# A change to a kernel

A Trainium2 kernel in raw Bass. Each change is traced through the code before it is run; then its result is given, and at the end why.

## The inputs

From the reference program:

~~~python
kernel_name = 'mk_vit_tower_d2_tok_img256_r4_a0c09e'
~~~

The reference program's inputs, by name, type and shape:

~~~text
x: float32 [8, 3, 128, 128]
L0_tok_Wp: float32 [768, 64]
L0_tok_bp: float32 [64]
L0_tok_W1: float32 [2, 64]
L0_tok_b1: float32 [64]
L0_tok_W2: float32 [64, 64]
L0_tok_b2: float32 [64]
L0_attn_Wq: float32 [512, 64]
L0_attn_Wk: float32 [64, 64]
L0_attn_Wv: float32 [64, 64]
L0_attn_Wo: float32 [64, 512]
L0_ffn_attention_mask: float32 [8, 1, 1, 1024]
L0_ffn_wr: float32 [64, 1]
L0_ffn_br: float32 [1]
L0_ffn_w1: float32 [64, 256]
L0_ffn_b1: float32 [256]
L0_ffn_w2: float32 [256, 64]
L0_ffn_b2: float32 [64]
L1_attn_edge_index: int32 [2, 16384]
L1_attn_edge_attr: float32 [16384, 3]
L1_attn_Wq: float32 [64, 64]
L1_attn_bq: float32 [64]
L1_attn_Wk: float32 [64, 64]
L1_attn_bk: float32 [64]
L1_attn_Wv: float32 [64, 64]
L1_attn_bv: float32 [64]
L1_attn_Wo: float32 [64, 64]
L1_attn_bo: float32 [64]
L1_attn_We: float32 [3, 8]
L1_attn_be: float32 [8]
L1_ffn_router_w: float32 [8, 64]
L1_ffn_w1: float32 [8, 64, 64]
L1_ffn_b1: float32 [8, 64]
L1_ffn_w2: float32 [8, 64, 64]
L1_ffn_b2: float32 [8, 64]
~~~

## The kernel

This version passes the check below. Parts that the changes do not touch are left out, as marked.

~~~python
import numpy as np
import concourse.bass as bass
from concourse import mybir
from contextlib import ExitStack
P = 128
BATCH, CH, SIDE, PATCH = 8, 3, 128, 16
NP = SIDE // PATCH
TOK = NP * NP
D = 64
HEADS = 8
HD = D // HEADS
EXPERTS = 8
HID = 4 * D
KX = CH * PATCH * PATCH // P
SC0 = 1.0 / float(np.sqrt(np.float32(8)))
SC0_INV = float(np.nextafter(np.float32(1) / np.float32(SC0), np.float32(4)))
FIELDS = {
    "wp": [("Wp", P, KX * D)],
    "pos": [("posW2", D + 2, D), ("posW1", 3, D), ("grid", 3, P)],
    "ident": [("ident", P, P), ("col_idx", P, 1), ("row_pow", P, 2)],
    "attn0": [("Wq0", P, 4 * D), ("Wk0", P, D), ("WoT", P, 4 * D)],
    "both": [("WvT", D, 2 * D), ("w1f", D, HID), ("wr", D, 1), ("Wq1", D, 2 * P), ("Wk1", D, 2 * P), ("Wv1", D, D)],
# ... lines 23 to 30 left out
TWICE = ("both", "expert")
def width(group):
    return sum(n for _, _, n in FIELDS[group])
def vit_tower(nc, I, packs, out):
# ... lines 35 to 38 left out
    ALU = mybir.AluOpType
    ACT = mybir.ActivationFunctionType
    X = mybir.AxisListType.X
    NT = BATCH * TOK
    SLOTS = NT // P
    HALF = NT // 2
    EDGES = I["L1_attn_edge_index"].shape[1]
    ROWE = EDGES // P
    KSEL = max(1, TOK // 2) - 1
    EPS = 1e-5
    WARM = 12
    EXPO = 127
    ABSENT = D * EXPO
    ctx = ExitStack()
    with ctx:
        def sb(name, shape, dt=fp32):
            return ctx.enter_context(nc.sbuf_tensor(name, shape, dt))
        def sem(name):
            return ctx.enter_context(nc.semaphore(name))
        pack = {g: sb(f"pack_{g}", [P, width(g)]) for g in FIELDS}
# ... lines 59 to 65 left out
        posW2, posW1, grid = at["posW2"], at["posW1"], at["grid"]
        ident = at["ident"]
# ... lines 68 to 70 left out
        w1f, b2f, ones_row, wr, br, b1f = at["w1f"], at["b2f"], at["ones_row"], at["wr"], at["br"], at["b1f"]
        w2f = at["w2f"].rearrange("p (k d) -> p k d", d=D)
        eye2, earlier = at["eye2"], at["earlier"]
        WqP = at["Wq1"].rearrange("d (g n) -> d g n", g=2)
        WkP = at["Wk1"].rearrange("d (g n) -> d g n", g=2)
        Wv1, Wo1, bv_rep, bo_rep, WeB, bq1, bk1 = (at[n] for n in ("Wv1", "Wo1", "bv_rep", "bo_rep", "We", "bq1", "bk1"))
        rwT, b2e, b1e = at["rwT"], at["b2e"], at["b1e"]
        w1e = at["w1e"].rearrange("d (e f) -> d e f", f=D)
        w2e = at["w2e"].rearrange("p (q d) -> p q d", d=D)
# ... lines 80 to 88 left out
        centre = sb("centre", [P, P])
        eps = sb("eps", [P, 1])
        bq_scaled = sb("bq_scaled", [P, 2])
        G = sb("G", [P, HEADS, D])
        ids = sb("ids", [P, ROWE], i32)
# ... lines 94 to 105 left out
        hT = [sb(f"hT{i}", [P, HALF]) for i in range(3)]
        sq = [sb(f"sq{i}", [P, HALF]) for i in range(4)]
        lv = [sb(f"lv{i}", [P, HALF]) for i in range(4)]
        rs = [sb(f"rs{i}", [P, HALF]) for i in range(4)]
        xC = [sb(f"xC{i}", [P, HALF]) for i in range(4)]
        xS = sb("xS", [P, HALF])
        resT = sb("resT", [P, HALF])
        resT3 = sb("resT3", [P, HALF])
        row_sum = sb("row_sum", [D, 2])
        Wo1c = sb("Wo1c", [D, D])
        bo1c = sb("bo1c", [1, D])
        wB = sb("wB", [P, 4, TOK])
        gateB = sb("gateB", [P, HALF])
        yG = sb("yG", [P, HALF])
        q0 = sb("q0", [P, 2, 4, HALF])
# ... lines 121 to 123 left out
        h4 = sb("h4", [P, SLOTS, D])
# ... lines 125 to 138 left out
        ET = sb("ET", [P, SLOTS, 4, P])
        rden = sb("rden", [P, SLOTS, HEADS])
        ctxn = sb("ctxn", [P, SLOTS, D])
        ctxT = sb("ctxT", [D, NT])
# ... lines 143 to 151 left out
        comb = sb("comb", [P, SLOTS, EXPERTS])
        combT = sb("combT", [EXPERTS, NT])
        part = sb("part", [P, SLOTS, EXPERTS])
        comb3 = sb("comb3", [P, SLOTS, 3, EXPERTS], bf16)
        comb3T = sb("comb3T", [3 * EXPERTS, NT], bf16)
        ge = sb("ge", [P, 4, NT])
        gs = sb("gs", [P, 4, NT])
        psum = ctx.enter_context(nc.psum_tensor("psum", [P, 8, 512], fp32))
        B = [psum[:, i, :] for i in range(8)]
        in_ids, in_wp, in_pos, in_ident, in_attn0, in_both, in_mid, in_expert, in_moe = (
            sem(f"in_{n}") for n in ("ids", "wp", "pos", "ident", "attn0", "both", "mid", "expert", "moe"))
        in_x = [sem(f"in_x{i}") for i in range(2)]
        in_attr, out_done = sem("in_attr"), sem("out_done")
        s_warm, const_edge, const_l1, const_moe = (sem(n) for n in ("warm_ready", "const_edge", "const_l1", "const_moe"))
        s_blk, s_centre = sem("mean64_ready"), sem("centre_ready")
        s_posh, s_posh_ev, s_g, s_g_ev, s_bq = sem("posh_ps"), sem("posh_ready"), sem("g_ps"), sem("g_ready"), sem("bq_scaled")
# ... lines 168 to 172 left out
        s_h, s_hc, s_sq, s_var, s_lv, s_rs, s_x = (sem("h_ready"), sem("centred_ps"), sem("square_ready"), sem("variance_ps"),
                                                   sem("log_ready"), sem("scale_ready"), sem("x_ready"))
# ... lines 175 to 181 left out
        s_wr, s_hid, s_gelu, s_y = sem("weights_ps"), sem("hid_ps"), sem("gelu_ready"), sem("ffn_ps")
        s_cmp, s_rank, s_gate, s_yg, s_res = (sem("ahead_ready"), sem("rank_ps"), sem("gate_ready"), sem("gated_ready"),
                                              sem("residual_ready"))
        s_h2, s_woc = sem("h2_ready"), sem("wo1_centred")
        s_vec = sem("vector_step")
        s_q1, s_q1_ev, s_k1, s_k1_ev = sem("q1_ps"), sem("q1_ready"), sem("k1_ps"), sem("k1_ready")
        s_v1, s_v1_ev = sem("v1_ps"), sem("v1_ready")
        s_sc1, s_mx1, s_sub1, s_exp1 = sem("scores1_ps"), sem("max1_done"), sem("shifted1"), sem("exp1_done")
# ... lines 190 to 192 left out
        s_lg, s_lgd, s_lgt, s_comb = sem("logits_ps"), sem("logit_gap"), sem("logit_tanh"), sem("comb_ready")
        s_eh, s_eg, s_cr, s_gs = sem("expert_hid_ps"), sem("expert_gelu"), sem("comb_rep_ps"), sem("expert_scaled")
        s_bar = sem("bar_ready")
        s_ct, s_ct_ev, s_fin, s_out_v, s_out_a = sem("combT_ps"), sem("combT_ready"), sem("moe_ps"), sem("out_dve"), sem("out_act")
        s_c3, s_c3_ev = sem("comb3T_ps"), sem("comb3T_ready")
        C3 = B[3][0:3 * EXPERTS, 0:NT // 2].bitcast(bf16)
        block = ctx.enter_context(nc.Block())
        def bc(ap, axis, n):
            u = ap.unsqueeze(axis)
            shape = list(u.shape)
            shape[axis] = n
            return u.broadcast_to(shape)
        @block.sync
        def _(sp):
            def load(dst, src, s):
                sp.dma_start(dst, src).then_inc(s, 16)
            load(Xt[:, :, 0:4, :], packs["x"][:, :, 0:4, :], in_x[0])
            load(Xt[:, :, 4:6, :], packs["x"][:, :, 4:6, :], in_x[1])
            load(pack["attn0"][:, :], packs["attn0"], in_attn0)
            for c in range(2):
                load(pack["both"][c * D:(c + 1) * D, :], packs["both"][0:D, :], in_both)
            load(pack["mid"][:, :], packs["mid"], in_mid)
            for c in range(2):
                load(pack["expert"][c * D:(c + 1) * D, :], packs["expert"][0:D, :], in_expert)
            load(pack["moe"][:, :], packs["moe"], in_moe)
            out_v = out.rearrange("(c s b) t d -> c (b t) s d", c=2, s=2)
            sp.wait_ge(s_out_a, 1)
            sp.dma_start(out_v[0], h4[:, 0:2, :]).then_inc(out_done, 16)
            sp.wait_ge(s_out_v, 1)
            sp.dma_start(out_v[1], h4[:, 2:4, :]).then_inc(out_done, 16)
            sp.wait_ge(out_done, 32)
        @block.gpsimd
        def _(pool):
            gp = nc.gpsimd
            gp.iota(iota16[:, :, :], [[1, 16], [0, P]], base=0, channel_multiplier=0,
                    allow_small_or_imprecise_dtypes=True).then_inc(const_edge, 1)
            gp.memset(mean64[:, :], 0.0).then_inc(s_blk, 1)
            pool.wait_ge(s_blk, 1)
            for c in range(2):
                half = slice(c * D, (c + 1) * D)
                gp.memset(mean64[half, half], 1.0 / D).then_inc(s_blk, 1)
                pool.wait_ge(s_blk, c + 2)
            gp.memset(eps[:, :], EPS).then_inc(s_blk, 1)
            pool.wait_ge(in_ident, 16)
            gp.tensor_copy(row_pow[:, :], row_pow_f).then_inc(const_edge, 1)
            gp.tensor_copy(ident_h[:, :], ident).then_inc(const_moe, 1)
            gp.memset(ones_h[:, :], 1.0).then_inc(const_l1, 1)
            gp.memset(biasP[:, :, :], 0.0).then_inc(const_l1, 1)
            gp.memset(attr[:, :], 1.0).then_inc(const_l1, 1)
            gp.memset(vB[:, :, :, :], 0.0).then_inc(const_l1, 1)
            pool.wait_ge(const_l1, 4)
            for u in range(2):
                gp.memset(vB[u * TOK:(u + 1) * TOK, :, :, u * (HD + 1) + HD:u * (HD + 1) + HD + 1], 1.0).then_inc(const_l1, 1)
                pool.wait_ge(const_l1, 5 + u)
            def scaled_Wo(s):
                pool.wait_ge(s_rinv, s + 1)
                for u in ((0, 1), (0,), (0,), (1,))[s]:
                    gp.tensor_tensor(WoS[:, s, 4 * u:4 * u + 4, :].rearrange("p (b n) d -> p b n d", b=2),
                                     bc(WoT[:, 2 * u:2 * u + 2, :], 1, 2),
                                     bc(top0[:, 2, s, 4 * u:4 * u + 4].rearrange("p (b n) -> p b n", b=2), 3, D),
                                     ALU.mult).then_inc(s_wos, 1)
            scaled_Wo(0)
            scaled_Wo(1)
            scaled_Wo(2)
            scaled_Wo(3)
            pool.wait_ge(s_edge, 1)
            gp.indirect_dma_start(out=attr[:, 0:3], out_offset=None, in_=I["L1_attn_edge_attr"],
                                  in_offset=bass.IndirectOffsetOnAxis(ap=edge_u[:, 0:1], axis=0)).then_inc(in_attr, 16)
            pool.wait_ge(in_mid, 16)
            gp.tensor_scalar(gate_bar[:, :], earlier, -2e-38, None, ALU.mult).then_inc(s_gbar, 1)
            pool.wait_ge(s_h, 2)
            pool.wait_ge(s_x, 2)
            gp.tensor_tensor(resT[:, :], hT[1][:, :], xC[1][:, :], ALU.add).then_inc(s_res, 1)
            pool.wait_ge(in_moe, 16)
            gp.tensor_copy(sel3[:, :, :].rearrange("k q m -> k (q m)"), at["sel3"]).then_inc(const_moe, 1)
            gp.tensor_scalar(bar[:, :, :], earlier8, -2e-38, None, ALU.mult).then_inc(s_bar, 1)
            pool.wait_ge(s_yg, 1)
            pool.wait_ge(s_res, 1)
            gp.tensor_tensor(hT[2][:, :], resT[:, :], yG[:, :], ALU.add).then_inc(s_h2, 1)
            pool.wait_ge(s_x, 4)
            pool.wait_ge(s_h2, 1)
            gp.tensor_tensor(resT3[:, :], hT[2][:, :], xC[3][:, :], ALU.add).then_inc(s_res3, 1)
        @block.scalar
        def _(act):
            sc = nc.scalar
            act.dma_start(pack["pos"][0:D + 2, :], packs["pos"][0:D + 2, :]).then_inc(in_pos, 16)
            act.dma_start(pack["wp"][:, :], packs["wp"]).then_inc(in_wp, 16)
            act.dma_start(ids[:, :], I["L1_attn_edge_index"][1, :].rearrange("(p e) -> p e", p=P)).then_inc(in_ids, 16)
            act.dma_start(pack["ident"][:, :], packs["ident"]).then_inc(in_ident, 16)
            sc.preload_act_table_set("natural_log_exp_and_others")
            def deviation(k):
                HC, V = ((B[1], B[2]), (B[7], B[0]), (B[0], B[1]), (B[6], B[1]))[k]
                act.wait_ge(s_hc, k + 1)
                sc.activation(sq[k][:, :], HC[:, 0:HALF], ACT.Square).then_inc(s_sq, 1)
                act.wait_ge(s_blk, 4)
                act.wait_ge(s_var, k + 1)
                sc.activation(lv[k][:, :], V[:, 0:HALF], ACT.Ln, bias=eps[:, 0:1]).then_inc(s_lv, 1)
                act.wait_ge(s_lv, k + 1)
                sc.activation(rs[k][:, :], lv[k][:, :], ACT.Exp, scale=-0.5).then_inc(s_rs, 1)
            act.wait_ge(s_posh, 1)
            sc.activation(posh[0:D, :], B[4][0:D, 0:P], ACT.Relu).then_inc(s_posh_ev, 1)
            act.wait_ge(s_emb, 1)
# ... lines 295 to 302 left out
            def mixed(s):
                act.wait_ge(s_m0, s + 1)
                sc.activation(M0[:, s, :], B[2 * s][:, 0:D], ACT.Copy).then_inc(s_m0_ev, 1)
# ... lines 306 to 337 left out
            def exp1(s):
                act.wait_ge(s_sub1, s + 1)
                sc.activation(E1[:, s, :, :], E1[:, s, :, :], ACT.Exp).then_inc(s_exp1, 1)
            def et_copy(s):
                act.wait_ge(s_et, s + 1)
                bank = B[2 + s % 2]
                sc.activation(ET[:, s, :, :].rearrange("p q n -> p (q n)"), bank[:, :], ACT.Copy).then_inc(s_et_ev_a, 1)
# ... lines 345 to 358 left out
            for q in range(4):
# ... lines 360 to 364 left out
                sc.activation(ge[:, q, :].rearrange("p (c t) -> p c t", c=2), psum[:, first:first + 2, at_:at_ + HALF],
                              ACT.Gelu, bias=b1e[:, q:q + 1]).then_inc(s_eg, 1)
            act.wait_ge(s_ct, 1)
            sc.activation(combT[:, :], B[1][0:EXPERTS, :], ACT.Copy).then_inc(s_ct_ev, 1)
            act.wait_ge(s_fin, 1)
            sc.activation(h4[:, 0:2, :].rearrange("p s d -> p (s d)"), B[4][:, 0:P], ACT.Copy).then_inc(s_out_a, 1)
        @block.vector
        def _(dve):
            ve = nc.vector
            step = [0]
            def link(ins):
                step[0] += 1
                ins.then_inc(s_vec, 1)
                dve.wait_ge(s_vec, step[0])
# ... lines 379 to 388 left out
            def hot(k):
                ve.tensor_tensor(onehot[:, 16 * k:16 * k + 16, :], bc(idb[:, k, :], 1, 16), iota16[:, :, :],
                                 ALU.is_equal).then_inc(s_hot, 1)
            hot(0)
            dve.wait_ge(in_ident, 16)
            dve.wait_ge(s_blk, 3)
            ve.tensor_tensor(centre[:, :], ident, mean64[:, :], ALU.subtract).then_inc(s_centre, 1)
            hot(1)
            hot(2)
            hot(3)
            def normal(k):
                HC = (B[1], B[7], B[0], B[6])[k]
                dve.wait_ge(s_hc, k + 1)
                dve.wait_ge(s_rs, k + 1)
                ve.tensor_tensor(xC[k][:, :], HC[:, 0:HALF], rs[k][:, :], ALU.mult).then_inc(s_x, 1)
            dve.wait_ge(s_g, 1)
            ve.tensor_copy(G[:, 0:HEADS:2, :], B[6][:, 0:256].rearrange("p (q c) -> p q c", c=D)).then_inc(s_g_ev, 1)
# ... lines 406 to 416 left out
            def softmax0_max(s):
                S = psum[:, 2 * s:2 * s + 2, 0:HALF].rearrange("p m (q t) -> p m q t", t=TOK)
                dve.wait_ge(s_sc0, s + 1)
                ve.tensor_reduce(top0[:, 0, s, :].rearrange("p (m q) -> p m q", m=2), S, X, ALU.max,
                                 negate=True).then_inc(s_mx0, 1)
            def softmax0_sum(s):
                dve.wait_ge(s_exp0, s + 1)
                ve.tensor_reduce(top0[:, 1, s, :], E0[:, s, :, :], X, ALU.add).then_inc(s_sum0, 1)
                dve.wait_ge(s_sum0, s + 1)
                ve.reciprocal(top0[:, 2, s, :], top0[:, 1, s, :]).then_inc(s_rinv, 1)
# ... lines 427 to 457 left out
            dve.wait_ge(in_mid, 16)
            ve.tensor_reduce(row_sum[:, 0:1], Wo1, X, ALU.add).then_inc(s_woc, 1)
            ve.tensor_reduce(row_sum[0:1, 1:2], bo_rep[0:1, :], X, ALU.add).then_inc(s_woc, 1)
            dve.wait_ge(s_woc, 2)
            ve.scalar_tensor_tensor(Wo1c[:, :], row_sum[:, 0:1].broadcast_to([D, D]), -1.0 / D, Wo1, ALU.mult, ALU.add).then_inc(s_woc, 1)
            ve.scalar_tensor_tensor(bo1c[:, :], row_sum[0:1, 1:2].broadcast_to([1, D]), -1.0 / D, bo_rep[0:1, :], ALU.mult,
                                    ALU.add).then_inc(s_woc, 1)
            normal(1)
            dve.wait_ge(s_wr, 1)
            dve.wait_ge(in_mid, 16)
            W = B[4][:, 0:HALF].rearrange("p (b n) -> p b n", n=TOK)
# ... lines 469 to 471 left out
            dve.wait_ge(s_gbar, 1)
            ve.tensor_tensor(ahead_h[:, :, :], gap[:, :, :], bc(gate_bar[:, :], 1, 4), ALU.is_gt).then_inc(s_cmp, 1)
            link(ve.tensor_scalar(wB[:, :, :].rearrange("p b n -> p (b n)"), B[4][:, 0:HALF], br, None, ALU.add))
            dve.wait_ge(s_rank, 1)
            ve.scalar_tensor_tensor(gateB[:, :], B[5][:, 0:HALF], float(TOK - 1 - KSEL), wB[:, :, :].rearrange("p b n -> p (b n)"),
                                    ALU.is_gt, ALU.mult).then_inc(s_gate, 1)
            dve.wait_ge(s_gate, 1)
            dve.wait_ge(s_y, 1)
            ve.tensor_tensor(yG[:, :], B[6][:, 0:HALF], gateB[:, :], ALU.mult).then_inc(s_yg, 1)
            dve.wait_ge(s_attrT, 1)
            ve.tensor_copy(attrT[:, :], B[7][0:4, 0:TOK]).then_inc(s_attrT_ev, 1)
            dve.wait_ge(s_eb, 1)
            dve.wait_ge(const_l1, 2)
            ve.tensor_scalar(biasP[:, :, :].rearrange("j g (h k) -> j g h k", h=4)[:, :, :, HD:HD + 1].rearrange("j g h k -> j g (h k)"),
                             B[7][0:TOK, D:D + HEADS].rearrange("j (g h) -> j g h", g=2), edge[:, 1:2], None, ALU.mult).then_inc(s_biasP, 1)
            normal(2)
            dve.wait_ge(s_kb, 1)
            for g in range(2):
                ins = ve.tensor_scalar(kbias[:, g, :], B[7][:, g * TOK:(g + 1) * TOK], bk1[:, g:g + 1],
                                       None, ALU.add)
            ins.then_inc(s_kb_ev, 1)
            dve.wait_ge(s_kb_ev, 1)
            for c in range(2):
                dve.wait_ge(s_k1, c + 3)
                if c == 1:
# ... lines 497 to 505 left out
            def softmax1_shift(s):
                c, j = s // 2, s % 2
                S = psum[:, 4 * c:4 * c + 4, j * P:(j + 1) * P].rearrange("p q (g t) -> p q g t", t=TOK)
                top = top1[:, s, :].rearrange("p (q g) -> p q g", g=2)
                dve.wait_ge(s_sc1, c + 1)
                ve.tensor_reduce(top, S, X, ALU.max).then_inc(s_mx1, 1)
                dve.wait_ge(s_mx1, s + 1)
                ve.tensor_tensor(E1[:, s, :, :].rearrange("p (q g) t -> p q g t", g=2), S, bc(top, 3, TOK),
                                 ALU.subtract).then_inc(s_sub1, 1)
# ... lines 515 to 526 left out
            for c in range(2):
                sl = slice(2 * c, 2 * c + 2)
                C = (B[4], B[5])[c][:, 0:2 * HEADS * (HD + 1)].rearrange("p (s q k) -> p s q k", s=2, k=HD + 1)
# ... lines 530 to 532 left out
                    ins = ve.tensor_tensor(ctxn[:, sl, 32 * g:32 * g + 32].rearrange("p s (q k) -> p s q k", k=HD),
                                           C[:, :, g:HEADS:2, 0:HD], bc(rden[:, sl, g:HEADS:2], 3, HD), ALU.mult)
                ins.then_inc(s_ctx, 1)
            normal(3)
            dve.wait_ge(s_lg, 1)
            link(ve.tensor_copy(lg[:, :, :].rearrange("p (c j) e -> p c (j e)", c=2), psum[:, 2:4, 0:2 * EXPERTS]))
            dve.wait_ge(in_moe, 16)
# ... lines 540 to 550 left out
            ve.scalar_tensor_tensor(lgd[:, :, :], lg[:, :, :], 2.0, bc(esum[:, :], 2, EXPERTS), ALU.mult,
                                    ALU.subtract).then_inc(s_lgd, 1)
            link(ve.tensor_scalar(mhalf[:, :, :].rearrange("p s e -> p (s e)"), erank[:, :], 2.0, 0.5, ALU.is_lt, ALU.mult))
            dve.wait_ge(s_lgt, 1)
            ve.scalar_tensor_tensor(comb[:, :, :], lgt[:, :, :], 1.0, mhalf[:, :, :], ALU.add, ALU.mult).then_inc(s_comb, 1)
            ve.scalar_tensor_tensor(comb3[:, :, 0, :], lgt[:, :, :], 1.0, mhalf[:, :, :], ALU.add, ALU.mult).then_inc(s_comb, 1)
            dve.wait_ge(s_comb, 2)
            link(ve.tensor_tensor(comb3[:, :, 1, :], comb[:, :, :], comb3[:, :, 0, :], ALU.subtract))
            link(ve.tensor_tensor(part[:, :, :], comb3[:, :, 0, :], comb3[:, :, 1, :], ALU.add))
            ve.tensor_tensor(comb3[:, :, 2, :], comb[:, :, :], part[:, :, :], ALU.subtract).then_inc(s_comb, 1)
            dve.wait_ge(s_c3, 1)
            ve.tensor_copy(comb3T[:, :], C3[:, :]).then_inc(s_c3_ev, 1)
            for q in range(4):
                dve.wait_ge(s_eg, q + 1)
                dve.wait_ge(s_cr, q + 1)
                for half in (slice(0, NT),) if q < 3 else (slice(0, HALF), slice(HALF, NT)):
                    ve.tensor_tensor(gs[:, q, half], ge[:, q, half], (B[2], B[0], B[1], B[3])[q][:, half],
                                     ALU.mult).then_inc(s_gs, 1)
            dve.wait_ge(s_fin, 2)
            ve.tensor_copy(h4[:, 2:4, :].rearrange("p s d -> p (s d)"), B[5][:, 0:P]).then_inc(s_out_v, 1)
        @block.tensor
        def _(pe):
            mm = nc.tensor.matmul
            rows = [slice(c * D, (c + 1) * D) for c in range(2)]
            def tr(o, i, n):
                return nc.tensor.transpose(o, i, ident[0:n, 0:n])
            def keep_clock(bank, n):
                for _ in range(n):
                    mm(B[bank][:, :], lhsT=warm[:, 0:P], rhs=warm[:, :], start=True, stop=True)
            pe.wait_ge(s_warm, 1)
            keep_clock(1, WARM - 3)
            pe.wait_ge(in_pos, 16)
            mm(B[4][0:D, 0:P], lhsT=posW1, rhs=grid, start=True, stop=True).then_inc(s_posh, 1)
            keep_clock(1, 4)
            pe.wait_ge(in_wp, 16)
            pe.wait_ge(in_x[0], 16)
            for q in range(4):
                for c in range(2):
                    mm(B[0][rows[c], 0:HALF], lhsT=Wp[:, q, :], rhs=Xt[:, c, q, :], start=(q == 0), stop=False)
            pe.wait_ge(s_posh_ev, 1)
            pe.wait_ge(s_warm, 2)
            for c in range(2):
                mm(B[0][rows[c], 0:HALF], lhsT=posW2, rhs=bc(posh[:, :], 1, 2), start=False, stop=False)
# ... lines 594 to 598 left out
            def last_rows(k):
                pe.wait_ge(s_hot, k + 1)
                pe.wait_ge(const_edge, 2)
                for j in range(16 * k, 16 * k + 16):
                    ins = mm(B[0][:, 2 * j:2 * j + 2], lhsT=onehot[:, j, :], rhs=row_pow[:, :], start=True, stop=True)
                ins.then_inc(s_expo, 1)
# ... lines 605 to 651 left out
            def shift0(s):
                pe.wait_ge(s_mx0, s + 1)
                for m in range(2):
                    ins = mm(B[2 * s + m][:, 0:HALF], lhsT=ident, rhs=bc(top0[:, 0, s, 4 * m:4 * m + 4], 2, TOK),
                             start=False, stop=True, skip_group_check=True)
                ins.then_inc(s_sub0, 1)
            def mix0(s):
                c, j = s // 2, s % 2
                pe.wait_ge(s_exp0, s + 1)
                pe.wait_ge(s_wos, s + 2)
                if s == 1:
                    pe.wait_ge(s_wosa, 1)
                elif s >= 2:
                    pe.wait_ge(s_wosd, s - 1)
                for q in range(4):
                    for b in range(2):
                        i = 4 * (q // 2) + 2 * b + q % 2
                        ins = mm(B[2 * s][rows[b], 0:D], lhsT=E0[:, s, i, :], rhs=WoS[:, s, i, :],
                                 start=(q == 0), stop=(q == 3))
                ins.then_inc(s_m0, 1)
            def out0(s):
                c, j = s // 2, s % 2
                pe.wait_ge(s_m0_ev, s + 1)
                pe.wait_ge(s_v0_ev, 1)
                pe.wait_ge(s_exp0, 3)
                for b in range(2):
                    tok = slice((2 * j + b) * TOK, (2 * j + b + 1) * TOK)
                    ins = mm(B[1 + 4 * b][rows[c], j * TOK:(j + 1) * TOK], lhsT=M0[rows[b], s, :], rhs=v0[rows[b], c, tok],
                             start=True, stop=True)
                ins.then_inc(s_o0, 1)
# ... lines 682 to 692 left out
            keep_clock(0, 3)
            mix0(0)
            pe.wait_ge(s_exp0, 2)
            keep_clock(2, 2)
            mix0(1)
            out0(0)
            mix0(2)
            out0(1)
            mix0(3)
            out0(2)
            pe.wait_ge(s_key, 1)
            tr(B[3][0:TOK, 0:P], last[:, 0, :], P).then_inc(s_keyT, 1)
            out0(3)
            keep_clock(2, 2)
            pe.wait_ge(s_h, 2)
            mm(B[7][:, 0:HALF], lhsT=centre[:, :], rhs=hT[1][:, :], start=True, stop=True).then_inc(s_hc, 1)
            keep_clock(2, 2)
            pe.wait_ge(s_sq, 2)
            mm(B[0][:, 0:HALF], lhsT=mean64[:, :], rhs=sq[1][:, :], start=True, stop=True).then_inc(s_var, 1)
            pe.wait_ge(in_mid, 16)
            for c in range(2):
                mm(B[6][rows[c], 0:HALF], lhsT=b2f, rhs=bc(ones_row, 1, 2), start=True, stop=False)
            keep_clock(2, 3)
            pe.wait_ge(s_edge, 1)
            pe.wait_ge(s_x, 2)
            for c in range(2):
                ins = mm(B[4][rows[c], 0:HALF], lhsT=wr[rows[c], :].broadcast_to([D, D]), rhs=xC[1][rows[c], :],
                         start=True, stop=True)
            ins.then_inc(s_wr, 1)
            for k in range(2):
                for c in range(2):
                    ins = mm(B[2 * k + c][:, 0:HALF], lhsT=w1f[rows[c], k * P:(k + 1) * P],
                             rhs=xC[1][rows[c], :], start=True, stop=True)
# ... lines 726 to 765 left out
            def scores1(c):
                pe.wait_ge(s_q1_ev, 2 * c + 1)
                pe.wait_ge(s_q1_v, 1)
                pe.wait_ge(s_k1_ev, 2 * c + 2)
                for j in range(2):
                    for g in range(2):
                        col = (2 * j + g) * TOK
                        for hh in range(4):
                            rows_ = slice(32 * hh, 32 * hh + HD + 1)
                            for b in range(2):
                                tok = c * HALF + j * P + b * TOK
                                ins = mm(B[4 * c + hh][b * D:(b + 1) * D, col:col + TOK], lhsT=qT1[rows_, g, tok:tok + TOK],
                                         rhs=kT1[rows_, g, tok:tok + TOK], start=True, stop=True)
                ins.then_inc(s_sc1, 1)
            def values1(c):
                pe.wait_ge(s_sub1, 2)
                for b in range(4):
                    for u in range(2):
                        ins = mm(B[c][rows[u], b * D:(b + 1) * D], lhsT=xC[2][rows[c], b * TOK:(b + 1) * TOK],
                                 rhs=Wv1[rows[c], :], start=True, stop=True)
                ins.then_inc(s_v1, 1)
            def probsT(s):
                pe.wait_ge(s_exp1, s + 1)
                bank = B[2 + s % 2]
                for q in range(4):
                    ins = tr(bank[:, q * P:(q + 1) * P], E1[:, s, 2 * q:2 * q + 2, :], P)
                ins.then_inc(s_et, 1)
            def context(c):
                for j in range(2):
                    s = 2 * c + j
                    if s < 3:
                        pe.wait_ge(s_et_ev_a, s + 1)
                    else:
                        pe.wait_ge(s_et_ev_v, 1)
                    for q in range(4):
                        for b in range(2):
                            col = (j * 4 + q) * 2 * (HD + 1)
                            ins = mm((B[4], B[5])[c][b * D:(b + 1) * D, col:col + 2 * (HD + 1)],
                                     lhsT=ET[:, s, q, b * TOK:(b + 1) * TOK], rhs=vB[:, 2 * s + b, q, :], start=True, stop=True)
                ins.then_inc(s_av, 1)
            scores1(0)
            pe.wait_ge(s_k1_ev, 4)
            pe.wait_ge(s_q1_ev, 3)
            keep_clock(4, 7)
            scores1(1)
            pe.wait_ge(s_sub1, 2)
            probsT(0)
            keep_clock(3, 2)
# ... lines 814 to 816 left out
            pe.wait_ge(s_et_ev_a, 1)
            keep_clock(2, 1)
            probsT(2)
            pe.wait_ge(s_et_ev_a, 2)
            keep_clock(3, 2)
            probsT(3)
            pe.wait_ge(s_sub1, 4)
            pe.wait_ge(s_v1_ev, 1)
            context(0)
            context(1)
            pe.wait_ge(s_h2, 1)
            pe.wait_ge(s_woc, 4)
            mm(B[6][:, 0:HALF], lhsT=centre[:, :], rhs=hT[2][:, :], start=True, stop=False, skip_group_check=True)
            for c in range(2):
                mm(B[6][rows[c], 0:HALF], lhsT=bo1c[:, :], rhs=bc(ones_row, 1, 2), start=False, stop=False, skip_group_check=True)
            keep_clock(3, 4)
            for c in range(2):
                pe.wait_ge(s_ctx, c + 1)
                for j in range(2):
                    ins = tr((B[7], B[0])[c][0:D, j * P:(j + 1) * P], ctxn[:, 2 * c + j, :], P)
                ins.then_inc(s_ctxT, 1)
            keep_clock(3, 1)
            for c in range(2):
                pe.wait_ge(s_ctxT_ev, c + 1)
                ins = mm(B[6][rows[c], 0:HALF], lhsT=Wo1c[:, :], rhs=ctxT[:, c * HALF:(c + 1) * HALF], start=False, stop=True,
                         skip_group_check=True)
            ins.then_inc(s_hc, 1)
            keep_clock(3, 2)
            pe.wait_ge(s_sq, 4)
# ... lines 846 to 857 left out
                             rhs=xC[3][rows[c], :], start=True, stop=True)
                if q % 2 == 1:
                    ins.then_inc(s_eh, 1)
            F = (B[4], B[5])
            pe.wait_ge(s_eg, 2)
            for c in range(2):
                for j in range(2):
                    mm(F[c][:, j * D:(j + 1) * D], lhsT=ctxT[:, (2 * c + j) * P:(2 * c + j + 1) * P], rhs=Wo1, start=(j == 0), stop=False,
                       skip_group_check=True)
                mm(F[c][:, 0:P], lhsT=ones_row, rhs=bc(bo_rep[0:1, :], 1, 2), start=False, stop=False, skip_group_check=True)
            pe.wait_ge(s_res3, 1)
            for j in range(2):
                for c in range(2):
                    mm(F[c][:, j * D:(j + 1) * D], lhsT=resT3[:, j * P:(j + 1) * P], rhs=ident[:, rows[c]], start=False,
                       stop=False, skip_group_check=True)
            pe.wait_ge(s_comb, 1)
            for s in range(SLOTS):
                ins = tr(B[1][0:EXPERTS, s * P:(s + 1) * P], comb[:, s, :], P)
            ins.then_inc(s_ct, 1)
            pe.wait_ge(s_comb, 3)
            pe.wait_ge(const_moe, 2)
            for s in range(SLOTS):
                ins = nc.tensor.transpose(C3[:, s * P:(s + 1) * P], comb3[:, s, :, :], ident_h[:, :])
# ... lines 881 to 883 left out
            for q in range(4):
                if q == 2:
                    pe.wait_ge(s_ct_ev, 1)
                mm((B[2], B[0], B[1], B[3])[q][:, :], lhsT=sel3[:, q, :], rhs=comb3T[:, :], start=True, stop=True).then_inc(s_cr, 1)
            pe.wait_ge(s_eg, 4)
            keep_clock(7, 3)
            for s in range(SLOTS):
                mm(F[s // 2][:, s % 2 * D:(s % 2 + 1) * D], lhsT=combT[:, s * P:(s + 1) * P], rhs=b2e, start=False, stop=False,
                   skip_group_check=True)
            for q in range(4):
                for s in range(SLOTS):
                    if q < 3:
                        pe.wait_ge(s_gs, q + 1)
                    else:
                        pe.wait_ge(s_gs, 4 + s // 2)
                    ins = mm(F[s // 2][:, s % 2 * D:(s % 2 + 1) * D], lhsT=gs[:, q, s * P:(s + 1) * P], rhs=w2e[:, q, :],
                             start=False, stop=(q == 3), skip_group_check=True)
                    if q == 3 and s % 2 == 1:
                        ins.then_inc(s_fin, 1)
_OUTS = [((8, 64, 64), 'float32')]
def kernel(**inputs):
    import numpy as _np
    import concourse.bacc as _bacc
# ... lines 907 to 909 left out
    I = {name: _np.asarray(value) for name, value in inputs.items()}
    f4 = _np.float32
    def blocks(a, axis):
        a = _np.moveaxis(a, axis, -1)
        o = _np.zeros(a.shape[:-1] + (2, 4, 32), f4)
        o[..., :HD] = a.reshape(a.shape[:-1] + (2, 4, HD))
        return o.reshape(a.shape[:-1] + (2, P))
    n = _np.arange(NP, dtype=f4) / f4(NP - 1)
    t = _np.arange(P) % TOK
    grid = _np.stack([_np.tile(_np.repeat(n, NP), 2), _np.tile(_np.tile(n, NP), 2), _np.ones(P, f4)])
# ... lines 920 to 929 left out
    sel3[_np.arange(3 * EXPERTS), _np.tile(e8, 3)] = 1
# ... lines 931 to 970 left out
    for group, parts in FIELDS.items():
        packed = _np.zeros((P, width(group)), f4)
        o = 0
        for name, rows, cols in parts:
# ... lines 975 to 980 left out
    packs = {}
    for name in list(arrays):
        a = arrays.pop(name)
        arrays[f"in_{name}_dram"] = a
        packs[name] = nc.dram_tensor(f"in_{name}_dram", a.shape, _mybir.dt.from_np(a.dtype), kind="ExternalInput").ap()
    args = {}
    for name in ("L1_attn_edge_index", "L1_attn_edge_attr"):
        a = _np.ascontiguousarray(I[name])
        arrays[f"in_{name}_dram"] = a
        args[name] = nc.dram_tensor(f"in_{name}_dram", a.shape, _mybir.dt.from_np(a.dtype), kind="ExternalInput").ap()
    outs = []
    for i, (shape, dtype) in enumerate(_OUTS):
        dt = _mybir.dt.from_np(_np.dtype(dtype))
        outs.append(nc.dram_tensor(f"out_{i}_dram", shape, dt, kind="ExternalOutput").ap())
# ... lines 995 to 998 left out
~~~

## The check

Each version is built for the chip and then run in the instruction-level simulator with its race detector on. The run must end, and the outputs must be finite and agree with the reference within bounds. A version can fail by a data race, a semaphore race, a deadlock, NaN or inf, wrong values, a read of memory that it has not written, or a refusal by the build. The simulator fills memory that was never written with NaN and refuses most reads of bytes that still belong to an earlier tile.

## Change 1, to the kernel above

~~~diff
--- before.py
+++ after.py
@@ -114,6 +114,7 @@
         row_sum = sb("row_sum", [D, 2])
         Wo1c = sb("Wo1c", [D, D])
         bo1c = sb("bo1c", [1, D])
+        bo_col = sb("bo_col", [P, 2])
         wB = sb("wB", [P, 4, TOK])
         gateB = sb("gateB", [P, HALF])
         yG = sb("yG", [P, HALF])
@@ -156,6 +157,7 @@
         comb3T = sb("comb3T", [3 * EXPERTS, NT], bf16)
         ge = sb("ge", [P, 4, NT])
         gs = sb("gs", [P, 4, NT])
+        yT = sb("yT", [P, 2, P])
         psum = ctx.enter_context(nc.psum_tensor("psum", [P, 8, 512], fp32))
         B = [psum[:, i, :] for i in range(8)]
         in_ids, in_wp, in_pos, in_ident, in_attn0, in_both, in_mid, in_expert, in_moe = (
@@ -182,7 +184,7 @@
         s_wr, s_hid, s_gelu, s_y = sem("weights_ps"), sem("hid_ps"), sem("gelu_ready"), sem("ffn_ps")
         s_cmp, s_rank, s_gate, s_yg, s_res = (sem("ahead_ready"), sem("rank_ps"), sem("gate_ready"), sem("gated_ready"),
                                               sem("residual_ready"))
-        s_h2, s_woc = sem("h2_ready"), sem("wo1_centred")
+        s_h2, s_woc, s_boc, s_boc_ev = sem("h2_ready"), sem("wo1_centred"), sem("bias_col_ps"), sem("bias_col_ready")
         s_vec = sem("vector_step")
         s_q1, s_q1_ev, s_k1, s_k1_ev = sem("q1_ps"), sem("q1_ready"), sem("k1_ps"), sem("k1_ready")
         s_v1, s_v1_ev = sem("v1_ps"), sem("v1_ready")
@@ -193,7 +195,7 @@
         s_lg, s_lgd, s_lgt, s_comb = sem("logits_ps"), sem("logit_gap"), sem("logit_tanh"), sem("comb_ready")
         s_eh, s_eg, s_cr, s_gs = sem("expert_hid_ps"), sem("expert_gelu"), sem("comb_rep_ps"), sem("expert_scaled")
         s_bar = sem("bar_ready")
-        s_ct, s_ct_ev, s_fin, s_out_v, s_out_a = sem("combT_ps"), sem("combT_ready"), sem("moe_ps"), sem("out_dve"), sem("out_act")
+        s_ct, s_ct_ev, s_fin, s_yT_v, s_yT_a, s_yR, s_out_v, s_out_a = sem("combT_ps"), sem("combT_ready"), sem("moe_ps"), sem("result_dve"), sem("result_act"), sem("result_rows_ps"), sem("out_dve"), sem("out_act")
         s_c3, s_c3_ev = sem("comb3T_ps"), sem("comb3T_ready")
         C3 = B[3][0:3 * EXPERTS, 0:NT // 2].bitcast(bf16)
         block = ctx.enter_context(nc.Block())
@@ -215,11 +217,12 @@
             for c in range(2):
                 load(pack["expert"][c * D:(c + 1) * D, :], packs["expert"][0:D, :], in_expert)
             load(pack["moe"][:, :], packs["moe"], in_moe)
-            out_v = out.rearrange("(c s b) t d -> c (b t) s d", c=2, s=2)
+            out_v = out.rearrange("(c s b) t d -> s (b t) c d", c=2, s=2)
+            h4_v = h4[:, :, :].rearrange("p (c s) d -> p s c d", c=2)
             sp.wait_ge(s_out_a, 1)
-            sp.dma_start(out_v[0], h4[:, 0:2, :]).then_inc(out_done, 16)
+            sp.dma_start(out_v[0], h4_v[:, 0, :, :]).then_inc(out_done, 16)
             sp.wait_ge(s_out_v, 1)
-            sp.dma_start(out_v[1], h4[:, 2:4, :]).then_inc(out_done, 16)
+            sp.dma_start(out_v[1], h4_v[:, 1, :, :]).then_inc(out_done, 16)
             sp.wait_ge(out_done, 32)
         @block.gpsimd
         def _(pool):
@@ -275,15 +278,19 @@
         @block.scalar
         def _(act):
             sc = nc.scalar
+            act.dma_start(ids[:, :], I["L1_attn_edge_index"][1, :].rearrange("(p e) -> p e", p=P)).then_inc(in_ids, 16)
+            act.dma_start(pack["wp"][:, :], packs["wp"]).then_inc(in_wp, 16)
             act.dma_start(pack["pos"][0:D + 2, :], packs["pos"][0:D + 2, :]).then_inc(in_pos, 16)
-            act.dma_start(pack["wp"][:, :], packs["wp"]).then_inc(in_wp, 16)
-            act.dma_start(ids[:, :], I["L1_attn_edge_index"][1, :].rearrange("(p e) -> p e", p=P)).then_inc(in_ids, 16)
             act.dma_start(pack["ident"][:, :], packs["ident"]).then_inc(in_ident, 16)
             sc.preload_act_table_set("natural_log_exp_and_others")
             def deviation(k):
                 HC, V = ((B[1], B[2]), (B[7], B[0]), (B[0], B[1]), (B[6], B[1]))[k]
                 act.wait_ge(s_hc, k + 1)
-                sc.activation(sq[k][:, :], HC[:, 0:HALF], ACT.Square).then_inc(s_sq, 1)
+                if k == 3:
+                    act.wait_ge(s_boc_ev, 1)
+                    sc.activation(sq[k][:, :], HC[:, 0:HALF], ACT.Square, bias=bo_col[:, 1:2]).then_inc(s_sq, 1)
+                else:
+                    sc.activation(sq[k][:, :], HC[:, 0:HALF], ACT.Square).then_inc(s_sq, 1)
                 act.wait_ge(s_blk, 4)
                 act.wait_ge(s_var, k + 1)
                 sc.activation(lv[k][:, :], V[:, 0:HALF], ACT.Ln, bias=eps[:, 0:1]).then_inc(s_lv, 1)
@@ -367,7 +374,10 @@
             act.wait_ge(s_ct, 1)
             sc.activation(combT[:, :], B[1][0:EXPERTS, :], ACT.Copy).then_inc(s_ct_ev, 1)
             act.wait_ge(s_fin, 1)
-            sc.activation(h4[:, 0:2, :].rearrange("p s d -> p (s d)"), B[4][:, 0:P], ACT.Copy).then_inc(s_out_a, 1)
+            sc.activation(yT[:, 0, :], B[4][:, 0:P], ACT.Identity, bias=bo_col[:, 0:1]).then_inc(s_yT_a, 1)
+            act.wait_ge(s_yR, 1)
+            sc.activation(h4[:, :, :].rearrange("p (c s) d -> p s c d", c=2)[:, 0, :, :],
+                          B[6][:, 0:P].rearrange("p (c d) -> p c d", c=2), ACT.Copy).then_inc(s_out_a, 1)
         @block.vector
         def _(dve):
             ve = nc.vector
@@ -397,7 +407,7 @@
             hot(2)
             hot(3)
             def normal(k):
-                HC = (B[1], B[7], B[0], B[6])[k]
+                HC = (B[1], B[7], B[0])[k]
                 dve.wait_ge(s_hc, k + 1)
                 dve.wait_ge(s_rs, k + 1)
                 ve.tensor_tensor(xC[k][:, :], HC[:, 0:HALF], rs[k][:, :], ALU.mult).then_inc(s_x, 1)
@@ -472,6 +482,8 @@
             dve.wait_ge(s_gbar, 1)
             ve.tensor_tensor(ahead_h[:, :, :], gap[:, :, :], bc(gate_bar[:, :], 1, 4), ALU.is_gt).then_inc(s_cmp, 1)
             link(ve.tensor_scalar(wB[:, :, :].rearrange("p b n -> p (b n)"), B[4][:, 0:HALF], br, None, ALU.add))
+            dve.wait_ge(s_boc, 1)
+            ve.tensor_copy(bo_col[:, :], B[3][:, HALF:HALF + 2]).then_inc(s_boc_ev, 1)
             dve.wait_ge(s_rank, 1)
             ve.scalar_tensor_tensor(gateB[:, :], B[5][:, 0:HALF], float(TOK - 1 - KSEL), wB[:, :, :].rearrange("p b n -> p (b n)"),
                                     ALU.is_gt, ALU.mult).then_inc(s_gate, 1)
@@ -484,12 +496,12 @@
             dve.wait_ge(const_l1, 2)
             ve.tensor_scalar(biasP[:, :, :].rearrange("j g (h k) -> j g h k", h=4)[:, :, :, HD:HD + 1].rearrange("j g h k -> j g (h k)"),
                              B[7][0:TOK, D:D + HEADS].rearrange("j (g h) -> j g h", g=2), edge[:, 1:2], None, ALU.mult).then_inc(s_biasP, 1)
-            normal(2)
             dve.wait_ge(s_kb, 1)
             for g in range(2):
                 ins = ve.tensor_scalar(kbias[:, g, :], B[7][:, g * TOK:(g + 1) * TOK], bk1[:, g:g + 1],
                                        None, ALU.add)
             ins.then_inc(s_kb_ev, 1)
+            normal(2)
             dve.wait_ge(s_kb_ev, 1)
             for c in range(2):
                 dve.wait_ge(s_k1, c + 3)
@@ -533,7 +545,10 @@
                     ins = ve.tensor_tensor(ctxn[:, sl, 32 * g:32 * g + 32].rearrange("p s (q k) -> p s q k", k=HD),
                                            C[:, :, g:HEADS:2, 0:HD], bc(rden[:, sl, g:HEADS:2], 3, HD), ALU.mult)
                 ins.then_inc(s_ctx, 1)
-            normal(3)
+            dve.wait_ge(s_hc, 4)
+            dve.wait_ge(s_boc_ev, 1)
+            dve.wait_ge(s_rs, 4)
+            ve.scalar_tensor_tensor(xC[3][:, :], B[6][:, 0:HALF], bo_col[:, 1:2], rs[3][:, :], ALU.add, ALU.mult).then_inc(s_x, 1)
             dve.wait_ge(s_lg, 1)
             link(ve.tensor_copy(lg[:, :, :].rearrange("p (c j) e -> p c (j e)", c=2), psum[:, 2:4, 0:2 * EXPERTS]))
             dve.wait_ge(in_moe, 16)
@@ -555,19 +570,25 @@
             ve.scalar_tensor_tensor(comb[:, :, :], lgt[:, :, :], 1.0, mhalf[:, :, :], ALU.add, ALU.mult).then_inc(s_comb, 1)
             ve.scalar_tensor_tensor(comb3[:, :, 0, :], lgt[:, :, :], 1.0, mhalf[:, :, :], ALU.add, ALU.mult).then_inc(s_comb, 1)
             dve.wait_ge(s_comb, 2)
-            link(ve.tensor_tensor(comb3[:, :, 1, :], comb[:, :, :], comb3[:, :, 0, :], ALU.subtract))
-            link(ve.tensor_tensor(part[:, :, :], comb3[:, :, 0, :], comb3[:, :, 1, :], ALU.add))
-            ve.tensor_tensor(comb3[:, :, 2, :], comb[:, :, :], part[:, :, :], ALU.subtract).then_inc(s_comb, 1)
+            ve.tensor_tensor(comb3[:, :, 1, :], comb[:, :, :], comb3[:, :, 0, :], ALU.subtract).then_inc(s_comb, 1)
+            ve.tensor_tensor(part[:, :, :], comb[:, :, :], comb3[:, :, 0, :], ALU.subtract).then_inc(s_comb, 1)
+            dve.wait_ge(s_comb, 4)
+            ve.tensor_tensor(comb3[:, :, 2, :], part[:, :, :], comb3[:, :, 1, :], ALU.subtract).then_inc(s_comb, 1)
             dve.wait_ge(s_c3, 1)
             ve.tensor_copy(comb3T[:, :], C3[:, :]).then_inc(s_c3_ev, 1)
             for q in range(4):
                 dve.wait_ge(s_eg, q + 1)
                 dve.wait_ge(s_cr, q + 1)
-                for half in (slice(0, NT),) if q < 3 else (slice(0, HALF), slice(HALF, NT)):
-                    ve.tensor_tensor(gs[:, q, half], ge[:, q, half], (B[2], B[0], B[1], B[3])[q][:, half],
-                                     ALU.mult).then_inc(s_gs, 1)
+                parts = [tile.rearrange("p (c s t) -> p c s t", c=2, s=2)
+                         for tile in (gs[:, q, :], ge[:, q, :], (B[2], B[0], B[1], B[3])[q])]
+                for js in (slice(0, 2),) if q < 3 else (slice(0, 1), slice(1, 2)):
+                    o, i, w = (tile[:, :, js, :] for tile in parts)
+                    ve.tensor_tensor(o, i, w, ALU.mult).then_inc(s_gs, 1)
             dve.wait_ge(s_fin, 2)
-            ve.tensor_copy(h4[:, 2:4, :].rearrange("p s d -> p (s d)"), B[5][:, 0:P]).then_inc(s_out_v, 1)
+            ve.tensor_scalar(yT[:, 1, :], B[5][:, 0:P], bo_col[:, 0:1], None, ALU.add).then_inc(s_yT_v, 1)
+            dve.wait_ge(s_yR, 2)
+            ve.tensor_copy(h4[:, :, :].rearrange("p (c s) d -> p s c d", c=2)[:, 1, :, :],
+                           B[7][:, 0:P].rearrange("p (c d) -> p c d", c=2)).then_inc(s_out_v, 1)
         @block.tensor
         def _(pe):
             mm = nc.tensor.matmul
@@ -578,15 +599,15 @@
                 for _ in range(n):
                     mm(B[bank][:, :], lhsT=warm[:, 0:P], rhs=warm[:, :], start=True, stop=True)
             pe.wait_ge(s_warm, 1)
-            keep_clock(1, WARM - 3)
-            pe.wait_ge(in_pos, 16)
-            mm(B[4][0:D, 0:P], lhsT=posW1, rhs=grid, start=True, stop=True).then_inc(s_posh, 1)
-            keep_clock(1, 4)
+            keep_clock(1, WARM)
             pe.wait_ge(in_wp, 16)
             pe.wait_ge(in_x[0], 16)
             for q in range(4):
                 for c in range(2):
                     mm(B[0][rows[c], 0:HALF], lhsT=Wp[:, q, :], rhs=Xt[:, c, q, :], start=(q == 0), stop=False)
+                if q == 1:
+                    pe.wait_ge(in_pos, 16)
+                    mm(B[4][0:D, 0:P], lhsT=posW1, rhs=grid, start=True, stop=True).then_inc(s_posh, 1)
             pe.wait_ge(s_posh_ev, 1)
             pe.wait_ge(s_warm, 2)
             for c in range(2):
@@ -693,16 +714,16 @@
             keep_clock(0, 3)
             mix0(0)
             pe.wait_ge(s_exp0, 2)
-            keep_clock(2, 2)
+            keep_clock(2, 1)
             mix0(1)
             out0(0)
             mix0(2)
             out0(1)
             mix0(3)
             out0(2)
+            out0(3)
             pe.wait_ge(s_key, 1)
             tr(B[3][0:TOK, 0:P], last[:, 0, :], P).then_inc(s_keyT, 1)
-            out0(3)
             keep_clock(2, 2)
             pe.wait_ge(s_h, 2)
             mm(B[7][:, 0:HALF], lhsT=centre[:, :], rhs=hT[1][:, :], start=True, stop=True).then_inc(s_hc, 1)
@@ -712,6 +733,11 @@
             pe.wait_ge(in_mid, 16)
             for c in range(2):
                 mm(B[6][rows[c], 0:HALF], lhsT=b2f, rhs=bc(ones_row, 1, 2), start=True, stop=False)
+            pe.wait_ge(s_woc, 4)
+            for n, row in enumerate((bo_rep[0:1, :], bo1c[:, :])):
+                for c in range(2):
+                    ins = mm(B[3][rows[c], HALF + n:HALF + n + 1], lhsT=row, rhs=ones_row[:, 0:1], start=True, stop=True)
+            ins.then_inc(s_boc, 1)
             keep_clock(2, 3)
             pe.wait_ge(s_edge, 1)
             pe.wait_ge(s_x, 2)
@@ -806,7 +832,7 @@
             scores1(0)
             pe.wait_ge(s_k1_ev, 4)
             pe.wait_ge(s_q1_ev, 3)
-            keep_clock(4, 7)
+            keep_clock(4, 6)
             scores1(1)
             pe.wait_ge(s_sub1, 2)
             probsT(0)
@@ -817,24 +843,21 @@
             pe.wait_ge(s_et_ev_a, 1)
             keep_clock(2, 1)
             probsT(2)
+            pe.wait_ge(s_sub1, 4)
+            pe.wait_ge(s_h2, 1)
+            mm(B[6][:, 0:HALF], lhsT=centre[:, :], rhs=hT[2][:, :], start=True, stop=False, skip_group_check=True)
             pe.wait_ge(s_et_ev_a, 2)
-            keep_clock(3, 2)
             probsT(3)
-            pe.wait_ge(s_sub1, 4)
             pe.wait_ge(s_v1_ev, 1)
             context(0)
             context(1)
-            pe.wait_ge(s_h2, 1)
-            pe.wait_ge(s_woc, 4)
-            mm(B[6][:, 0:HALF], lhsT=centre[:, :], rhs=hT[2][:, :], start=True, stop=False, skip_group_check=True)
-            for c in range(2):
-                mm(B[6][rows[c], 0:HALF], lhsT=bo1c[:, :], rhs=bc(ones_row, 1, 2), start=False, stop=False, skip_group_check=True)
-            keep_clock(3, 4)
             for c in range(2):
                 pe.wait_ge(s_ctx, c + 1)
                 for j in range(2):
                     ins = tr((B[7], B[0])[c][0:D, j * P:(j + 1) * P], ctxn[:, 2 * c + j, :], P)
                 ins.then_inc(s_ctxT, 1)
+                if c == 0:
+                    keep_clock(3, 2)
             keep_clock(3, 1)
             for c in range(2):
                 pe.wait_ge(s_ctxT_ev, c + 1)
@@ -858,23 +881,22 @@
                              rhs=xC[3][rows[c], :], start=True, stop=True)
                 if q % 2 == 1:
                     ins.then_inc(s_eh, 1)
-            F = (B[4], B[5])
+            Y = (B[4], B[5])
+            blocks = [slice(j * P, (j + 1) * P) for j in range(2)]
+            keep_clock(0, 3)
             pe.wait_ge(s_eg, 2)
-            for c in range(2):
-                for j in range(2):
-                    mm(F[c][:, j * D:(j + 1) * D], lhsT=ctxT[:, (2 * c + j) * P:(2 * c + j + 1) * P], rhs=Wo1, start=(j == 0), stop=False,
-                       skip_group_check=True)
-                mm(F[c][:, 0:P], lhsT=ones_row, rhs=bc(bo_rep[0:1, :], 1, 2), start=False, stop=False, skip_group_check=True)
             pe.wait_ge(s_res3, 1)
             for j in range(2):
+                mm(Y[j][:, 0:P], lhsT=ident, rhs=resT3[:, blocks[j]], start=True, stop=False, skip_group_check=True)
                 for c in range(2):
-                    mm(F[c][:, j * D:(j + 1) * D], lhsT=resT3[:, j * P:(j + 1) * P], rhs=ident[:, rows[c]], start=False,
-                       stop=False, skip_group_check=True)
+                    mm(Y[j][rows[c], 0:P], lhsT=Wo1, rhs=ctxT[:, c * HALF + j * P:c * HALF + (j + 1) * P], start=False, stop=False,
+                       skip_group_check=True)
+            keep_clock(0, 2)
             pe.wait_ge(s_comb, 1)
             for s in range(SLOTS):
                 ins = tr(B[1][0:EXPERTS, s * P:(s + 1) * P], comb[:, s, :], P)
             ins.then_inc(s_ct, 1)
-            pe.wait_ge(s_comb, 3)
+            pe.wait_ge(s_comb, 5)
             pe.wait_ge(const_moe, 2)
             for s in range(SLOTS):
                 ins = nc.tensor.transpose(C3[:, s * P:(s + 1) * P], comb3[:, s, :, :], ident_h[:, :])
@@ -886,20 +908,23 @@
                     pe.wait_ge(s_ct_ev, 1)
                 mm((B[2], B[0], B[1], B[3])[q][:, :], lhsT=sel3[:, q, :], rhs=comb3T[:, :], start=True, stop=True).then_inc(s_cr, 1)
             pe.wait_ge(s_eg, 4)
-            keep_clock(7, 3)
-            for s in range(SLOTS):
-                mm(F[s // 2][:, s % 2 * D:(s % 2 + 1) * D], lhsT=combT[:, s * P:(s + 1) * P], rhs=b2e, start=False, stop=False,
-                   skip_group_check=True)
+            keep_clock(6, 3)
+            for j in range(2):
+                for c in range(2):
+                    mm(Y[j][rows[c], 0:P], lhsT=b2e, rhs=combT[:, c * HALF + j * P:c * HALF + (j + 1) * P], start=False, stop=False,
+                       skip_group_check=True)
             for q in range(4):
-                for s in range(SLOTS):
-                    if q < 3:
-                        pe.wait_ge(s_gs, q + 1)
-                    else:
-                        pe.wait_ge(s_gs, 4 + s // 2)
-                    ins = mm(F[s // 2][:, s % 2 * D:(s % 2 + 1) * D], lhsT=gs[:, q, s * P:(s + 1) * P], rhs=w2e[:, q, :],
-                             start=False, stop=(q == 3), skip_group_check=True)
-                    if q == 3 and s % 2 == 1:
+                for j in range(2):
+                    pe.wait_ge(s_gs, q + 1 if q < 3 else 4 + j)
+                    for c in range(2):
+                        ins = mm(Y[j][rows[c], 0:P], lhsT=w2e[:, q, :], rhs=gs[:, q, c * HALF + j * P:c * HALF + (j + 1) * P],
+                                 start=False, stop=(q == 3), skip_group_check=True)
+                    if q == 3:
                         ins.then_inc(s_fin, 1)
+            pe.wait_ge(s_yT_a, 1)
+            tr(B[6][:, 0:P], yT[:, 0, :], P).then_inc(s_yR, 1)
+            pe.wait_ge(s_yT_v, 1)
+            tr(B[7][:, 0:P], yT[:, 1, :], P).then_inc(s_yR, 1)
 _OUTS = [((8, 64, 64), 'float32')]
 def kernel(**inputs):
     import numpy as _np
~~~

### Trace

1. The hunks, in order.
- New SBUF `bo_col` [128,2] and `yT` [128,2,128]; new semaphores `s_boc`, `s_boc_ev`, `s_yT_v`, `s_yT_a`, `s_yR`.
- SP: the stores are split by `s` instead of `c`.
- ACT: loads reordered; `deviation(3)` takes the bias `bo_col[:, 1:2]`; the tail writes `yT[:,0]` from B4, then `h4` from B6.
- DVE: `normal` loses k=3; `bo_col` copied from `B[3][:, 256:258]`; `normal(2)` moved behind the `kbias` ops; `xC[3]` by `scalar_tensor_tensor`; `s_comb` counts to 5; `gs` split by j; the tail uses `yT[:,1]` and B7.
- PE: `posW1` matmul moved inside the B0 group; `keep_clock` counts changed; `out0(3)` ahead of the key transpose; four N=1 matmuls into B3; centre matmul into B6 moved ahead of `probsT(3)`; `keep_clock(3, 2)` after c=0; accumulation now feature-major in `Y`; `keep_clock(0, 3)`, `keep_clock(0, 2)`, `keep_clock(6, 3)`; two final transposes.

2. `posW1` move. It writes B4 with `start=True`, a different bank from the open B0 group, so B0's bits stay. `s_posh` fires at q==1, before `pe.wait_ge(s_posh_ev, 1)`; no cycle forms.

3. `bo_col` values. For n=0,1 and c=0,1: `lhsT=row` [1,64], `rhs` [1,1], output partitions 64c..64c+63, column 256+n. Each is a single matmul; the n=1 start clears bits, not data, as the Trainium skill page "PSUM — Partial Sum Buffer" states. `pe.wait_ge(s_woc, 4)` covers `bo1c`. In the printed lines DVE raises `s_woc` behind `in_mid` and its own `s_woc` 2, ahead of `normal(1)`, so that wait can be met.

4. B3 before the new matmuls. The key transpose wrote `B[3][0:TOK, 0:P]` shortly before. Its reader is left out. PE has passed `s_h` 2 and `s_sq` 2 by then, and the columns differ (0:128 against 256:258).

5. B3 after the new matmuls. PE continues:
`keep_clock(2, 3)`, `pe.wait_ge(s_edge, 1)`, `pe.wait_ge(s_x, 2)`, the B4 matmuls (`s_wr` 1), then `mm(B[2 * k + c][:, 0:HALF], lhsT=w1f...)`.
Trips: (k,c)=(0,0) B0, (0,1) B1, (1,0) B2, (1,1) B3, all 128 partitions, columns 0:256.
DVE order: `normal(1)` (`s_x` 2), `wait_ge(s_wr, 1)`, the gap ops, `ahead_h`, the linked `wB` op, `wait_ge(s_boc, 1)`, then `ve.tensor_copy(bo_col[:, :], B[3][:, HALF:HALF + 2])`.
Does anything order the (1,1) matmul against that copy? The last DVE event PE has seen is `s_x` 2, which precedes the copy. PE has no wait on `s_boc_ev`; the only waits on it are on ACT in `deviation(3)` and on DVE. The copy waits on `s_boc` 1 and, earlier, `s_wr` 1, both raised before the `w1f` loop. So neither direction is ordered. The bytes are disjoint (0:256 against 256:258), but bank and quadrants are the same. The Trainium skill page "PSUM — Partial Sum Buffer" states that two engines on one bank and quadrant at once collide even at disjoint columns, and that PSUM is guarded by bank, not by address. ACT's gelu read of B3 (lines left out) also falls in this window. This is an unordered PSUM bank conflict, present on every schedule as a missing edge.

6. `normal(2)` after `kbias`. `kbias` waits on `s_kb` 1. If PE raised `s_kb` only after `s_x` 3, this would deadlock. The producer is left out; the printed `kbias` op reads B7 and `bk1`, not `xC[2]`. The printed lines show no cycle.

7. Centre matmul into B6 moved earlier. `scores1(1)` writes B4..B7; the DVE subtracts that read them end at `s_sub1` 4, and `pe.wait_ge(s_sub1, 4)` stands directly before it. `s_h2` 1 covers `hT[2]`. `context` writes B4 and B5 only, the transposes B7 and B0, `keep_clock` B3, so B6's bits survive until the `Wo1c` matmuls add. With `keep_clock(3, 2)` removed, `probsT(3)` still has `s_et_ev_a` 2 before writing B3.

8. `keep_clock(3, 2)` at c==0. B3 was read by the DVE copy of ET slot 3; `context(1)` waits `s_et_ev_v` 1 at s=3, earlier in PE's stream. That wait closes it.

9. Bias algebra. B6 now lacks `bo1c`; ACT computes Square(x + bias) and DVE (B6 + `bo_col[:,1]`)·`rs[3]`. B6 partitions are (c,d), and `bo_col` holds the row for both halves. One PSUM tensor input, and a [128,1] SBUF pointer guarded on ACT and on DVE by `s_boc_ev` 1. The values agree with the old form.

10. `s_comb`. Increments: comb 1, comb3[0] 2, comb3[1] 3, part 4, comb3[2] 5. DVE waits 2 and 4, PE waits 1 and 5. All increments come from DVE in order. `part − comb3[1]` is the residual left after two bf16 terms, the third term as before.

11. `keep_clock(0, 3)` before `s_eg` 2. The banks of the expert hidden matmuls (`first`, `at_`) are left out, so B0's readers at that point cannot be listed. Later, q=1 of the `sel3` loop writes B0 after these fillers in PE order.

12. `Y` accumulation. `Y[j]` starts with `ident`×`resT3[:, blocks[j]]`, `start=True` over 128 partitions, columns 0:128; every later matmul adds on partitions 64c.. with token columns c·256+j·128: (j,c)=(0,0) 0, (0,1) 256, (1,0) 128, (1,1) 384. The `gs` view `(c s t)` with s=j selects the same columns; `s_gs` runs 1,2,3, then 4 for j=0 and 5 for j=1, matching `4 + j`. `combT` is covered by `s_ct_ev` 1 at q==2. `keep_clock(6, 3)` follows `s_eg` 4 and PE's earlier use of `xC[3]`, the last B6 reader printed.

13. Tail. `s_fin` 1 releases ACT on B4 while PE writes only B5. `yT[:,0]` transposed into B6 gives [token, (c,d)], copied to `h4` slots 0 and 2; DVE fills slots 1 and 3 from B7 after `s_yR` 2. `out_v[s]` is [(b t), c, d], matching `h4_v[:, s]`; batch 4c+2s+b equals slot 2c+s. Each store waits on its own writer.

14. Weighing. The arithmetic, counts and layouts hold in steps 7 to 13. The fault that the printed lines show is step 5: the DVE read of `B[3][:, 256:258]` and the PE write of `B[3][:, 0:256]` share a bank with no semaphore between them, early in layer 0's feed-forward part. It comes before the open points of steps 6 and 11. The forecast is a data race as a PSUM bank conflict; a pass would need the detector to judge those accesses by bytes alone.

Verdict before the run: it fails with a data race (chance of passing: 30 in 100).

### Result

The version failed with a data race.

~~~text
PsumBankConflict: PSUM bank conflict (core 0): DVE READ(psum) and the earlier PE WRITE(psum) both use PSUM bank 3, partitions 0-31, and nothing orders them: the earlier instruction is PE instruction #259 and engine DVE is only synchronized with PE instructions through #255.
Prior Instruction I-787 :  PE Matmult out=[dt.float32@psum_set+1536:[[4096, 128], [1, 256]]] in=[dt.float32@xC1_set+16384:[[256, 64], [1, 256]], dt.float32@pack_both_set+61760:[[961, 64], [1, 128]]] start_tensor_calc=True stop_tensor_calc=True tile_size=(64, 128) tile_position=(64, 0)  update:S[hid_ps]++1
Current Instruction I-350 : DVE TensorCopy wait:S[bias_col_ps]>=1 out=[dt.float32@bo_col_set:[[2, 128], [1, 2]]] in=[dt.float32@psum_set+1792:[[4096, 128], [1, 2]]]  update:S[bias_col_ready]++1
  Fi
~~~

## Trying a fix

Step 5 found this fault. PE #259 is the (k,c)=(1,1) `w1f` matmul, whose output offset 1536 is B3; DVE I-350 is the `bo_col` copy at offset 1792, column 256. DVE knows PE only through #255, the last `s_wr` matmul, and PE never waits on `s_boc_ev`.

~~~diff
--- before.py
+++ after.py
@@ -473,4 +473,6 @@
             ve.scalar_tensor_tensor(bo1c[:, :], row_sum[0:1, 1:2].broadcast_to([1, D]), -1.0 / D, bo_rep[0:1, :], ALU.mult,
                                     ALU.add).then_inc(s_woc, 1)
+            dve.wait_ge(s_boc, 1)
+            ve.tensor_copy(bo_col[:, :], B[3][:, HALF:HALF + 2]).then_inc(s_boc_ev, 1)
             normal(1)
             dve.wait_ge(s_wr, 1)
@@ -483,6 +485,4 @@
             ve.tensor_tensor(ahead_h[:, :, :], gap[:, :, :], bc(gate_bar[:, :], 1, 4), ALU.is_gt).then_inc(s_cmp, 1)
             link(ve.tensor_scalar(wB[:, :, :].rearrange("p b n -> p (b n)"), B[4][:, 0:HALF], br, None, ALU.add))
-            dve.wait_ge(s_boc, 1)
-            ve.tensor_copy(bo_col[:, :], B[3][:, HALF:HALF + 2]).then_inc(s_boc_ev, 1)
             dve.wait_ge(s_rank, 1)
             ve.scalar_tensor_tensor(gateB[:, :], B[5][:, 0:HALF], float(TOK - 1 - KSEL), wB[:, :, :].rearrange("p b n -> p (b n)"),
@@ -740,4 +740,5 @@
             ins.then_inc(s_boc, 1)
             keep_clock(2, 3)
+            pe.wait_ge(s_boc_ev, 1)
             pe.wait_ge(s_edge, 1)
             pe.wait_ge(s_x, 2)
~~~

PE now waits for the copy's completion before any `w1f` matmul, so B3 is not shared. The copy stands before `normal(1)`, and PE raises `s_boc` without needing `s_x` 2; its `s_woc` 4 is raised by DVE earlier, so no cycle forms. The count of `s_boc_ev` stays 1. Remaining risk lies in later hunks that the first fault may hide, chiefly `normal(2)` and the fillers, which rest on left-out lines. Chance of passing: 80 in 100.

The patched version passed the check.

The run confirms that the patch closes the conflict in the simulator; it was not run on a chip. The patch cures the fault and keeps the rest of the change. It gives up an overlap: `normal(1)` now stands behind `s_boc` 1, and PE holds the `wr` matmuls as well as the `w1f` loop for the copy. The PE wait could stand just before the loop, but the `wr` matmuls would still wait for `s_x` 2, which `normal(1)` raises and which DVE now issues after the copy. Neither hunk was tested alone.

## Why change 1 failed

The rule that decides the case is in the message and in the Trainium skill page "PSUM — Partial Sum Buffer": two engines on one bank and quadrant collide even at disjoint columns. The change adds both the bias matmuls into `B[3][:, HALF:HALF + 2]` and the DVE read of them, and it is this added read that the `w1f` loop meets. By that page a chip is harmed when the two overlap: a `PSUM_COLLISION` error, and the colliding read, here the bias, can return wrong data (not run).

The trace in hindsight. The forecast before the first run was right, and step 5 decided it. Step 4's remark that the columns differ is no ground for safety: the message reports a conflict at disjoint columns. Steps 4, 6 and 11 rested on left-out lines, as did step 5's remark on ACT's gelu read of B3; the message names no such pair. The patched version leaves `normal(2)` behind `kbias`, `keep_clock(0, 3)` and the B3 bias matmuls as they are, so those doubts are settled for the simulator, as are the counts and layouts of steps 7 to 13. The message settles step 14's doubt: the detector judges those accesses, by two engines in PSUM, by bank and partitions, not bytes.

To carry over. When a change parks a small result in spare columns of a PSUM bank, list the accesses of every other engine to that bank and quadrant, reads included, before and after it, and check that the evacuating read is ordered against each of them. Disjoint columns in one bank and quadrant do not keep two engines apart.
